# Final-block attention normalisation split between ScalarE and VectorE, with TensorE score and transpose work reordered in the block turns

A Trainium2 kernel in raw Bass, reviewed for correctness before it was run.

## The reference

~~~python
import numpy as np
import jax
import jax.numpy as jnp
def _softmax(x, axis=-1):
    return jax.nn.softmax(x, axis=axis)
def _gelu(x):
    return jax.nn.gelu(x, approximate=True)
def _silu(x):
    return jax.nn.silu(x)
def _sigmoid(x):
    return jax.nn.sigmoid(x)
def _layernorm(x, axis=-1, eps=1e-05):
    m = jnp.mean(x, axis=axis, keepdims=True)
    v = jnp.var(x, axis=axis, keepdims=True)
    return (x - m) / jnp.sqrt(v + eps)
def _scatter_add(tgt, idx, src, axis=0):
    return tgt.at[idx].add(src)
def _segment_sum(src, seg, n):
    return jax.ops.segment_sum(src, seg, n)
kernel_name = 'mk_recurrent_d1_jaxref_r8_d90832'
def setup_inputs(seed: int=0):
    np.random.seed(seed)
    _w = jnp.asarray
    def _L0_attn_setup():
        import jax, jax.numpy as jnp
        import numpy as np
        HID = 128
        RATIO = 4
        SELECT_K = 64
        WINDOW = 32
        N_HEADS = 16
        SCALE = 1.0 / np.sqrt(HID // N_HEADS)
        def _adjust(t, L):
            cur = t.shape[1]
            if cur < L:
                return jnp.pad(t, ((0, 0), (0, L - cur), (0, 0)))
            return t[:, :L]
        def _attend(x, Wq, bq, Wk, bk, Wv, bv):
            q = x @ Wq + bq
            k = x @ Wk + bk
            v = x @ Wv + bv
            s = jnp.einsum('...qd,...kd->...qk', q, k) * SCALE
            p = jax.nn.softmax(s, axis=-1)
            return jnp.einsum('...qk,...kd->...qd', p, v)
        key = jax.random.key(seed)
        ks = jax.random.split(key, 12)
        std = 0.02
        d = {'hidden_states': jax.random.normal(ks[0], (4, 512, HID), jnp.float32), 'Wq': jax.random.normal(ks[1], (HID, HID), jnp.float32) * std, 'bq': jnp.zeros((HID,), jnp.float32), 'Wk': jax.random.normal(ks[2], (HID, HID), jnp.float32) * std, 'bk': jnp.zeros((HID,), jnp.float32), 'Wv': jax.random.normal(ks[3], (HID, HID), jnp.float32) * std, 'bv': jnp.zeros((HID,), jnp.float32), 'Wo': jax.random.normal(ks[4], (3 * HID, HID), jnp.float32) * std, 'bo': jnp.zeros((HID,), jnp.float32), 'Wg': jax.random.normal(ks[5], (HID, 3), jnp.float32) * std, 'bg': jnp.zeros((3,), jnp.float32), 'Wc': jax.random.normal(ks[6], (RATIO * HID, HID), jnp.float32) * std, 'bc': jnp.zeros((HID,), jnp.float32), 'Ws': jax.random.normal(ks[7], (HID, 1), jnp.float32) * std, 'bs': jnp.zeros((1,), jnp.float32)}
        return d
    _L0_attn_in = _L0_attn_setup()
    def _L0_ffn_setup():
        import jax, jax.numpy as jnp
        import numpy as np
        HEADS = 8
        DIM = 128
        DIM_KEY = 64
        NUM_KEYS = 32
        TOPK = 16
        key = jax.random.key(seed)
        k1, k2, k3, k4, k5 = jax.random.split(key, 5)
        b, n = (4, 256)
        x = jax.random.normal(k1, (b, n, DIM), dtype=jnp.float32)
        Wq = jax.random.normal(k2, (2 * HEADS * DIM_KEY, DIM), dtype=jnp.float32) * 0.02
        keys = jax.random.normal(k3, (HEADS, NUM_KEYS, 2, DIM_KEY), dtype=jnp.float32)
        W_down = jax.random.normal(k4, (8192, DIM), dtype=jnp.float32)
        W_up = jax.random.normal(k5, (8192, DIM), dtype=jnp.float32)
        return {'x': x, 'Wq': Wq, 'keys': keys, 'W_down': W_down, 'W_up': W_up}
    _L0_ffn_in = _L0_ffn_setup()
    _d = {'L0_attn_hidden_states': _L0_attn_in['hidden_states'], 'L0_attn_Wq': _L0_attn_in['Wq'], 'L0_attn_bq': _L0_attn_in['bq'], 'L0_attn_Wk': _L0_attn_in['Wk'], 'L0_attn_bk': _L0_attn_in['bk'], 'L0_attn_Wv': _L0_attn_in['Wv'], 'L0_attn_bv': _L0_attn_in['bv'], 'L0_attn_Wo': _L0_attn_in['Wo'], 'L0_attn_bo': _L0_attn_in['bo'], 'L0_attn_Wg': _L0_attn_in['Wg'], 'L0_attn_bg': _L0_attn_in['bg'], 'L0_attn_Wc': _L0_attn_in['Wc'], 'L0_attn_bc': _L0_attn_in['bc'], 'L0_attn_Ws': _L0_attn_in['Ws'], 'L0_attn_bs': _L0_attn_in['bs'], 'L0_ffn_Wq': _L0_ffn_in['Wq'], 'L0_ffn_keys': _L0_ffn_in['keys'], 'L0_ffn_W_down': _L0_ffn_in['W_down'], 'L0_ffn_W_up': _L0_ffn_in['W_up']}
    _x0 = _d['L0_attn_hidden_states']
    _d['L0_attn_hidden_states'] = jax.random.normal(jax.random.fold_in(jax.random.key(seed), 1), (8, 512, 128), dtype=_x0.dtype)
    del _x0
    return _d
def reference(L0_attn_hidden_states, L0_attn_Wq, L0_attn_bq, L0_attn_Wk, L0_attn_bk, L0_attn_Wv, L0_attn_bv, L0_attn_Wo, L0_attn_bo, L0_attn_Wg, L0_attn_bg, L0_attn_Wc, L0_attn_bc, L0_attn_Ws, L0_attn_bs, L0_ffn_Wq, L0_ffn_keys, L0_ffn_W_down, L0_ffn_W_up):
    def _L0_attn_ref(hidden_states, Wq, bq, Wk, bk, Wv, bv, Wo, bo, Wg, bg, Wc, bc, Ws, bs):
        import jax, jax.numpy as jnp
        import numpy as np
        HID = 128
        RATIO = 4
        SELECT_K = 64
        WINDOW = 32
        N_HEADS = 16
        SCALE = 1.0 / np.sqrt(HID // N_HEADS)
        def _adjust(t, L):
            cur = t.shape[1]
            if cur < L:
                return jnp.pad(t, ((0, 0), (0, L - cur), (0, 0)))
            return t[:, :L]
        def _attend(x, Wq, bq, Wk, bk, Wv, bv):
            q = x @ Wq + bq
            k = x @ Wk + bk
            v = x @ Wv + bv
            s = jnp.einsum('...qd,...kd->...qk', q, k) * SCALE
            p = jax.nn.softmax(s, axis=-1)
            return jnp.einsum('...qk,...kd->...qd', p, v)
        B, L, H = hidden_states.shape
        gates = jax.nn.sigmoid(hidden_states @ Wg + bg)
        gates = gates / (gates.sum(-1, keepdims=True) + 1e-06)
        pad_c = -L % RATIO
        xc = jnp.pad(hidden_states, ((0, 0), (0, pad_c), (0, 0)))
        blocks = xc.reshape(B, -1, RATIO * H)
        compressed = blocks @ Wc + bc
        comp_out = _adjust(_attend(compressed, Wq, bq, Wk, bk, Wv, bv), L)
        k_eff = min(SELECT_K, L)
        scores = (hidden_states @ Ws + bs)[..., 0]
        _, idx = jax.lax.top_k(scores, k_eff)
        idx = jnp.sort(idx, axis=-1)
        selected = jnp.take_along_axis(hidden_states, idx[..., None], axis=1)
        sel_out = _adjust(_attend(selected, Wq, bq, Wk, bk, Wv, bv), L)
        W = min(WINDOW, L)
        pad_w = -L % W
        xw = jnp.pad(hidden_states, ((0, 0), (0, pad_w), (0, 0)))
        Lp = xw.shape[1]
        starts = np.arange(0, Lp - W + 1, W // 2)
        widx = starts[:, None] + np.arange(W)
        win = xw[:, widx]
        win_ctx = _attend(win, Wq, bq, Wk, bk, Wv, bv)
        win_out = _adjust(win_ctx.reshape(B, -1, H), L)
        combined = jnp.concatenate([comp_out * gates[..., 0:1], sel_out * gates[..., 1:2], win_out * gates[..., 2:3]], axis=-1)
        out = combined @ Wo + bo
        out = out * 0.5 + hidden_states * 0.5
        mu = out.mean(-1, keepdims=True)
        var = out.var(-1, keepdims=True)
        return (out - mu) * jax.lax.rsqrt(var + 1e-06)
    def _L0_ffn_ref(x, Wq, keys, W_down, W_up):
        import jax, jax.numpy as jnp
        import numpy as np
        HEADS = 8
        DIM = 128
        DIM_KEY = 64
        NUM_KEYS = 32
        TOPK = 16
        b, n, d = x.shape
        q = (x @ Wq.T).reshape(b, n, 2, HEADS, DIM_KEY).transpose(2, 0, 1, 3, 4)
        sim = jnp.einsum('pbnhd,hkpd->pbnhk', q, keys)
        sx, ix = jax.lax.top_k(sim[0], TOPK)
        sy, iy = jax.lax.top_k(sim[1], TOPK)
        all_scores = (sx[..., :, None] + sy[..., None, :]).reshape(b, n, HEADS, TOPK * TOPK)
        scores, pk_indices = jax.lax.top_k(all_scores, TOPK)
        wd = W_down[pk_indices]
        wu = W_up[pk_indices]
        h = jnp.einsum('bnd,bnhkd->bnhk', x, wd)
        h = jax.nn.gelu(h, approximate=False)
        h = h * jax.nn.softmax(scores, axis=-1)
        return jnp.einsum('bnhk,bnhkd->bnd', h, wu)
    x = L0_attn_hidden_states
    xn = _layernorm(x, axis=-1)
    s = _L0_attn_ref(xn, L0_attn_Wq, L0_attn_bq, L0_attn_Wk, L0_attn_bk, L0_attn_Wv, L0_attn_bv, L0_attn_Wo, L0_attn_bo, L0_attn_Wg, L0_attn_bg, L0_attn_Wc, L0_attn_bc, L0_attn_Ws, L0_attn_bs)
    g = _silu(_L0_ffn_ref(xn, L0_ffn_Wq, L0_ffn_keys, L0_ffn_W_down, L0_ffn_W_up))
    x = x + s * g
    return x
_drawn_inputs = setup_inputs
def setup_inputs(seed=0):
    import zlib
    import numpy as np
    out = dict(_drawn_inputs(seed))
    spreads = {'L0_attn_bq': (0.0, 0.8),
     'L0_attn_bk': (0.0, 0.8),
     'L0_attn_bv': (0.0, 0.8),
     'L0_attn_bo': (0.0, 0.1),
     'L0_attn_bg': (0.0, 0.8),
     'L0_attn_bc': (0.0, 0.8)}
    factors = {'L0_attn_Wq': 8.0,
     'L0_attn_Wk': 8.0,
     'L0_attn_Wv': 8.0,
     'L0_attn_Wo': 6.203,
     'L0_attn_Wg': 8.0,
     'L0_attn_Wc': 8.0,
     'L0_attn_Ws': 8.0}
    for name, (base, spread) in spreads.items():
        noise = np.random.default_rng([zlib.crc32(name.encode()), seed]).standard_normal(out[name].shape)
        drawn = base * np.exp(spread * noise) if base else spread * noise
        out[name] = jnp.asarray(drawn.astype(out[name].dtype))
    for name, factor in factors.items():
        out[name] = (out[name] * factor).astype(out[name].dtype)
    return out
~~~

## The kernel before

This version passed the check below.

Parts that the change does not touch are left out, as marked.

~~~python
from contextlib import ExitStack
import concourse.bass as bass
from concourse import mybir
from concourse.alu_op_type import AluOpType as ALU
F32 = mybir.dt.float32
BF16 = mybir.dt.bfloat16
ACT = mybir.ActivationFunctionType
AX_X = mybir.AxisListType.X
P = 128
RATIO = 4
SELECT_K = 64
WINDOW = 32
STEP_W = WINDOW // 2
N_HEADS = 16
COMP, SEL, WIN = range(3)
HEADS = 8
KEYS = 32
DKEY = 64
TOPK = 16
VECS = 2 * HEADS
SLOTS = 22
PAIRS = [(5, 0), (6, 0), (7, 0), (0, 7), (0, 6), (0, 5), (0, 4), (0, 3), (0, 2), (0, 1), (2, 0),
# ... lines 23 to 26 left out
CANDS = len(PAIRS)
THIRDS = CANDS - 1 - 2 * SLOTS
TWO = 2 * CANDS
# ... lines 30 to 49 left out
OUT_SCALE = 2 * 1e5
OWN = 64.0
TAKEN = -1e30
NO_SCORE = -3.3e38
STRUCK = -1e38
SPILL = 1e37
HALF_V = VECS // 2
HALF_H = HEADS // 2
EIGHTHS = KEYS // 4
PARTS = VECS * EIGHTHS
TIES = PARTS + VECS
def program(nc, x, wq, bq, wk, bk, wv, bv, wo, bo, wg, bg, wc, bc, ws, bs,
            ffn_wq, ffn_keys, ffn_down, ffn_up, out):
    B, L, D = x.shape
    assert D == P and L % P == 0 and B % 2 == 0
    TB = L // P
    TILES = B * TB
    BLOCKS = L // RATIO
    WPT = P // WINDOW
    WKEYS = STEP_W * (WPT - 1) + WINDOW
    WTOK = STEP_W * WPT * (TB - 1) + WKEYS
    CS = BLOCKS + SELECT_K
    LAST = 2
    SCALE = float((D // N_HEADS) ** -0.5)
    HK = HEADS * KEYS
    assert TB == 4 and BLOCKS == P and TB * WKEYS + CS <= 512 and 2 * HK <= 512
    ctx = ExitStack()
    with ctx:
        def sb(name, shape, dt=F32):
            return ctx.enter_context(nc.sbuf_tensor(name, shape, dt))
        def bank(name):
            return ctx.enter_context(nc.psum_tensor(name, [P, 512], F32))
        def sem(name):
            return ctx.enter_context(nc.semaphore(name))
# ... lines 84 to 93 left out
        last_c, last_f = sim_bank
        last_out = [out_bank, t_bank]
        ident = sb("ident", [P, P])
        ones_row = sb("ones_row", [1, TB * P])
# ... lines 98 to 174 left out
        spare = sb("spare", [P, TB, D])
        sq2, var2, rstd2, nmr2 = (sb(n, [P, TB]) for n in ("sq2", "var2", "rstd2", "nmr2"))
        s_norm = [sb(f"s_norm{i}", [P, TB, D]) for i in range(2)]
        top = [sb(f"top{i}", [P, VECS, TOPK]) for i in range(3)]
        above = sb("above", [P, VECS, KEYS], BF16)
# ... lines 180 to 202 left out
        st2 = sb("st2", [P, TB, 6])
        mv2 = sb("mv2", [P, TB, 2])
        c_sb = sb("c_sb", [TWO, L])
        actT = sb("actT", [TWO, L])
# ... lines 207 to 215 left out
        FWQ_DMAS, ZW_DMAS, DOWN_DMAS, LATE_DMAS = 2, 2 + 4, 2, 9 + 1 + 1
# ... lines 217 to 243 left out
        last_past, last_square, last_kept, last_wgt, blocks_scaled = (
            sem(n) for n in ("last_past", "last_square", "last_kept", "last_wgt", "blocks_scaled"))
        late_act, last_act, last_norm, last_step, last_done = (
            sem(n) for n in ("late_act", "last_act", "last_norm", "last_step", "last_done"))
        last_moments = [sem("last_moments0"), sem("last_moments1")]
        act_done, f_ready, tanh_done, f_out = sem("act_done"), sem("f_ready"), sem("tanh_done"), sem("f_out")
        sel_step, rankT_ready, rankT_out, pick_done = (
# ... lines 251 to 260 left out
        X_PARTS = [(0, 1), (1, 2), (2, 4), (4, B)]
        NORM_GROUPS = [(0, 1), (1, 2), (2, 4), (4, 6), (6, B)]
        POOL_NORMS = [1, 2, 4, 6]
        ACT_NORMS = [3, 5, 7]
        assert sorted([0] + POOL_NORMS + ACT_NORMS) == list(range(B))
        M_UNITS = 11
# ... lines 267 to 276 left out
        CONSTS, PLACES = 5 + WPT, 4
# ... lines 278 to 330 left out
        def _(pool):
# ... lines 332 to 405 left out
            def past_of(n):
# ... lines 407 to 409 left out
                nc.gpsimd.tensor_tensor(past[:, :, :], gap[n % 4][:, :, :],
                                        last8[n % 2][:, :, 7:8].to_broadcast([P, HEADS, CANDS]),
                                        ALU.subtract).then_inc(past_done, 1)
            def count_matrix():
                pool.wait_ge(ahead_done, 1)
# ... lines 415 to 483 left out
            def norm2(b):
                pool.wait_ge(squares2, b + 1)
                nc.gpsimd.tensor_scalar(var2[:, :], sq2[:, :], 1.0 / D, 4e-6, ALU.mult, ALU.add).then_inc(norm2_step, 1)
                pool.wait_ge(norm2_step, b + 1)
                nc.gpsimd.tensor_tensor(rstd2[:, :], var2[:, :], neg_half[:, 0:TB], ALU.pow).then_inc(norm2_ready, 1)
            def gate_silu(b):
                pool.wait_ge(f_out, b + 1)
# ... lines 491 to 493 left out
            def gate_attention(b):
                pool.wait_ge(y_step, 2 * b + 1)
                pool.wait_ge(s_done, b + 1)
                if b >= 1:
                    pool.wait_ge(y_done, b)
                nc.gpsimd.tensor_tensor(y3[:, :, :], y1[:, :, :], s_norm[b % 2][:, :, :],
                                        ALU.mult).then_inc(y_step, 1)
            def add_input(b):
# ... lines 502 to 505 left out
            def turn(n):
# ... lines 507 to 534 left out
                elif n < TILES - 1:
# ... lines 536 to 543 left out
                    if b >= 2:
                        add_input(b - 2)
                else:
                    past_of(n - 2)
                    weigh(n - 4)
# ... lines 549 to 585 left out
            def last_variances(k):
                t = slice(LAST * k, LAST * k + LAST)
                pool.wait_ge(last_moments[k], 2)
                nc.gpsimd.tensor_scalar(var2[:, t], mv2[:, t, 1], 1.0, 4e-6, ALU.mult, ALU.add).then_inc(last_moments[k], 1)
                pool.wait_ge(last_moments[k], 3)
                nc.gpsimd.tensor_tensor(rstd2[:, t], var2[:, t], neg_half[:, t], ALU.pow).then_inc(last_moments[k], 1)
            late_product()
            pool.wait_ge(s_done, B - 1)
# ... lines 594 to 597 left out
        def _(act):
# ... lines 599 to 656 left out
            for b in range(B):
                act.wait_ge(xt_full, b + 1)
                if b == 0:
                    nc.scalar.activation(xT_all[:, 0:P], scratch[0][:, 0:P], ACT.Copy).then_inc(xt_first, 1)
                    nc.scalar.activation(xT_all[:, P:L], scratch[0][:, P:L], ACT.Copy).then_inc(xt_out, 1)
                else:
                    nc.scalar.activation(xT_all[:, bass.ts(b, L)], scratch[b % 2][:, :], ACT.Copy).then_inc(xt_out, 1)
                if b == 0:
# ... lines 665 to 712 left out
            def unit(b, k, outs):
                act.wait_ge(unit_full, m_unit(b, k) + 1)
                for dst, cols, bias, scale in outs:
                    src = scratch[m_unit(b, k) % 2][0:dst.shape[0], cols:cols + dst.shape[1]]
                    if bias is None:
                        last = nc.scalar.activation(dst, src, ACT.Copy)
                    else:
                        last = nc.scalar.activation(dst, src, ACT.Identity, bias=bias[:, 0:1], scale=scale)
                last.then_inc(unit_out, 1)
# ... lines 722 to 727 left out
            def norm_attention(b):
# ... lines 729 to 731 left out
                for j in range(TB):
                    last = nc.scalar.activation(s_norm[b % 2][:, j, :], out_bank[:, bass.ts(j, D)], ACT.Copy,
                                                scale=rstd2[:, j:j + 1])
                last.then_inc(s_done, 1)
            def weights_out(b):
# ... lines 737 to 773 left out
            def last_tanh(k):
# ... lines 775 to 777 left out
                t = slice(LAST * k, LAST * k + LAST)
                f_v = (last_f if k else f_bank)[:, :].rearrange("p (t d) -> p t d", t=TB)[:, t, :]
                nc.scalar.activation(tanh_f[:, t, :], f_v, ACT.Tanh, scale=0.5).then_inc(f_out, 1)
            def last_norms(k):
                act.wait_ge(last_moments[k], 5)
                for j in range(LAST * k, LAST * k + LAST):
                    half = nc.scalar.activation(s_norm[(B - 1) % 2][:, j, :], last_out[k][:, bass.ts(j, D)], ACT.Identity,
                                                bias=nmr2[:, j:j + 1], scale=rstd2[:, j:j + 1])
                half.then_inc(last_norm, 1)
            def window_exps(b, tiles=range(TB)):
                act.wait_ge(max_done, b + 1)
# ... lines 789 to 810 left out
            def pick_matrix(b):
                if b == 0:
                    act.wait_ge(rankT_out, 1)
                    act.wait_ge(consts, CONSTS)
                else:
                    act.wait_ge(pick_done, b)
                for t in range(TB):
# ... lines 818 to 821 left out
            def turn(n):
# ... lines 823 to 848 left out
                elif j == 2:
# ... lines 850 to 856 left out
                    if b < B - 1:
                        unit(b, U_VW, [(vw[:, :], 0, bv_sb, 1.0)])
                    else:
                        unit(b, U_COMP, [(csT[:, 0:BLOCKS], 0, bc_sb, 1.0)])
                elif n < TILES - 1:
# ... lines 862 to 869 left out
                    unit(b, U_QK, [(qcs[:, :], 0, bqs_sb, SCALE), (kcs[:, :], CS, bk_sb, 1.0)])
                else:
                    take_topT(n - 1)
                    out_by_of(n - 3)
                    unit(b, U_SEL, [(csT[:, BLOCKS:CS], 0, None, 1.0)])
                    take_gaps(n - 1)
                    norm_attention(b - 1)
                    take_sides(n - 2)
                    take_topT(n)
                    unit(b, U_QK, [(qcs[:, :], 0, bqs_sb, SCALE), (kcs[:, :], CS, bk_sb, 1.0)])
                    exps(n - 3)
                    take_gaps(n)
            take_queries(0)
            take_topT(2)
            take_sides(0)
            unit(0, U_KW, [(kw[:, :], 0, bk_sb, 1.0)])
            take_gaps(2)
            take_masks()
            out_by_of(0)
            unit(0, U_VW, [(vw[:, :], 0, bv_sb, 1.0)])
            take_rank()
            pick_matrix(0)
            take_sides(1)
            unit(0, U_COMP, [(csT[:, 0:BLOCKS], 0, bc_sb, 1.0)])
            unit(0, U_SEL, [(csT[:, BLOCKS:CS], 0, None, 1.0)])
            exps(0)
            unit(0, U_QK, [(qcs[:, :], 0, bqs_sb, SCALE), (kcs[:, :], CS, bk_sb, 1.0)])
            for n in range(TB, TILES):
                turn(n)
            out_by_of(TILES - 3)
            unit(B - 1, U_VW, [(vw[:, :], 0, bv_sb, 1.0)])
            unit(B - 1, U_V, [(vcs[:, :], 0, bv_sb, 1.0)])
            window_exps(B - 1, range(LAST))
            take_sides(TILES - 2)
            window_exps(B - 1, range(LAST, TB))
            block_exps(B - 1)
            take_sides(TILES - 1)
            last_squares()
            take_window_values(B - 1)
            take_block_values(B - 1)
            exps(TILES - 3)
            take_window_probs(B - 1)
            take_block_probs(B - 1)
            last_exps(TILES - 2)
            last_exps(TILES - 1)
            late_tanh()
            last_tanh(0)
            last_norms(0)
            last_tanh(1)
            last_norms(1)
        @block.vector
        def _(dve):
            def stats_of(src, st, mv, counter, before, done):
                for j in range(TB):
                    last = nc.vector.bn_stats(st[:, j, :], src(j))
                last.then_inc(counter, 1)
                dve.wait_ge(counter, before + 1)
                for j in range(TB):
                    last = nc.vector.bn_aggr(mv[:, j, :], st[:, j, :])
                last.then_inc(done, 1)
            def row_stats(b):
                t = TB * b
                stats_of(lambda j: x_sb[:, t + j, :], st1[:, t:t + TB, :], mv1[:, t:t + TB, :], stats1, b, mean1)
            dve.wait_ge(consts, 2)
            for at, length, i, j, di, dj in pair_runs():
                last = nc.vector.tensor_tensor(rank_sum[:, :, at:at + length],
                                               bass.AP(ident, i, [[P, P], [2 * TOPK, HALF_H], [di, length]]),
                                               bass.AP(ident, TOPK + j, [[P, P], [2 * TOPK, HALF_H], [dj, length]]),
                                               ALU.add)
            last.then_inc(gaps_step, 1)
            nc.vector.tensor_tensor(rank_first[:, :], bass.AP(ident, 0, [[P, P], [2 * TOPK, HALF_H]]),
                                    bass.AP(ident, TOPK, [[P, P], [2 * TOPK, HALF_H]]), ALU.add).then_inc(gaps_step, 1)
            dve.wait_ge(x_in[0], 16)
            row_stats(0)
            dve.wait_ge(consts, 3)
            dve.wait_ge(keysT_ready, 1)
            for half in range(2):
                c = slice(half * DKEY, (half + 1) * DKEY)
                last = nc.vector.tensor_copy(keysT[c, :, half, :], f_bank[c, 0:HK].rearrange("p (h k) -> p h k", k=KEYS))
            last.then_inc(keysT_out, 1)
            dve.wait_ge(x_in[1], 16)
            row_stats(1)
            dve.wait_ge(norm1_ready, 1)
            for t in range(TB):
                last = nc.vector.tensor_scalar(xn_all[:, t, :], x_sb[:, t, :], rstd1[:, t:t + 1],
                                               nmr1[:, t:t + 1], ALU.mult, ALU.add)
            last.then_inc(xn_done[0], 1)
            dve.wait_ge(gaps_step, 2)
            nc.vector.tensor_tensor(gaps_of[:, :, :], rank_first[:, :].unsqueeze(2).to_broadcast([P, HALF_H, CANDS]),
                                    rank_sum[:, :, :], ALU.subtract).then_inc(gaps_of_done, 1)
            dve.wait_ge(x_in[2], 16)
            row_stats(2)
# ... lines 962 to 1001 left out
            def sum_above(n):
                dve.wait_ge(struck, n + 1)
                if counted_by_tensor(n):
                    dve.wait_ge(counted, n - TB + 1)
                    marks = sim_bank[n % 2][:, 0:PARTS].rearrange("p (v k) -> p v k", v=VECS)
                else:
                    marks = above[:, :, :]
                nc.vector.tensor_reduce(sim_bank[n % 2][:, PARTS:TIES], marks, AX_X, ALU.add
# ... lines 1010 to 1012 left out
            def spill_above(n):
                dve.wait_ge(summed_above, n + 1)
                nc.vector.scalar_tensor_tensor(tie_slots(n),
                                               sim_bank[n % 2][:, PARTS:TIES].unsqueeze(2).to_broadcast([P, VECS, 8]), 2.0,
                                               rank_row[:, 7:15].unsqueeze(1).to_broadcast([P, VECS, 8]),
                                               ALU.mult, ALU.subtract).then_inc(spill_done, 1)
            def put_ties(n):
                dve.wait_ge(spill_done, n + 1)
# ... lines 1021 to 1049 left out
            def select_tokens(n):
# ... lines 1051 to 1057 left out
                for r in range(SELECT_K // 8):
# ... lines 1059 to 1071 left out
                    dve.wait_ge(sel_step, k)
                    src, dst = dst, (sel_b if dst is sel_a else sel_a)
                k += 1
                chain(k, nc.vector.tensor_scalar(sel_mask[:, :], src[:, :], NO_SCORE, None, ALU.is_equal))
# ... lines 1076 to 1166 left out
            first_turns()
            for n in range(TB, TILES):
                turn(n)
            n, b = TILES - 1, B - 1
            def late_gelu():
                dve.wait_ge(c_ready, TILES - TB)
                dve.wait_ge(f_ready, B - 2)
                nc.vector.tensor_tensor(actT[:, :], geluT[:, bass.ts(B - 2, L)], c_bank[0:TWO, :],
                                        ALU.mult).then_inc(late_act, 1)
            def last_past_of(m):
                dve.wait_ge(last8_done, m + 1)
                dve.wait_ge(sideT_ready, m)
                nc.vector.tensor_tensor(past[:, :, :],
                                        t_bank[:, 0:HEADS * CANDS].rearrange("p (h c) -> p h c", c=CANDS),
                                        last8[m % 2][:, :, 7:8].to_broadcast([P, HEADS, CANDS]),
                                        ALU.subtract).then_inc(last_past, 1)
            def last_gelu(k):
                tiles = slice(LAST * k * P, (LAST * k + LAST) * P)
                bank = c_bank if k else last_c
                dve.wait_ge(c_ready, TILES - TB + LAST * (k + 1))
                if k == 0:
                    dve.wait_ge(f_ready, B - 1)
                nc.vector.tensor_tensor(actT[:, tiles], geluT[:, bass.ds(b * L + LAST * k * P, LAST * P)],
                                        bank[0:TWO, tiles], ALU.mult).then_inc(last_act, 1)
            def last_stats(k):
                tiles = range(LAST * k, LAST * k + LAST)
                if k == 0:
                    dve.wait_ge(half_out, 1)
                else:
                    dve.wait_ge(out_ready, B)
                for j in tiles:
                    last = nc.vector.bn_stats(st2[:, j, :], last_out[k][:, bass.ts(j, D)])
                last.then_inc(last_moments[k], 1)
                dve.wait_ge(last_moments[k], 1)
                for j in tiles:
                    last = nc.vector.bn_aggr(mv2[:, j, :], st2[:, j, :])
                last.then_inc(last_moments[k], 1)
            def last_means(k):
                t = slice(LAST * k, LAST * k + LAST)
                dve.wait_ge(last_moments[k], 4)
                nc.vector.scalar_tensor_tensor(nmr2[:, t], mv2[:, t, 0], -1.0, rstd2[:, t],
                                               ALU.mult, ALU.mult).then_inc(last_moments[k], 1)
            def last_weigh(m):
                dve.wait_ge(rden_done, m + 1)
                nc.vector.tensor_tensor(last_wgts[m % 2][:, :, :], last_prob[m % 2][:, :, :],
                                        last_rden[m % 2][:, :].unsqueeze(2).to_broadcast([P, HEADS, CANDS]),
                                        ALU.mult).then_inc(last_wgt, 1)
            def late_half():
                dve.wait_ge(f_ready, B - 1)
                dve.wait_ge(s_done, B - 1)
                dve.wait_ge(y_step, 2 * (B - 2))
                nc.vector.scalar_tensor_tensor(y1[:, :, :], last_f[:, :].rearrange("p (t d) -> p t d", t=TB), 0.5,
                                               s_norm[(B - 2) % 2][:, :, :], ALU.mult, ALU.mult).then_inc(y_step, 1)
            def keep_last(m):
                k = m - (TILES - LAST)
                dve.wait_ge(count_ready, m + 1)
                nc.vector.scalar_tensor_tensor(last_drop[k][:, :, :].rearrange("p h c -> p (h c)"),
                                               (t_bank if k else f_bank)[:, 0:HEADS * CANDS], OUT_SCALE,
                                               gap[m % 4][:, :, :].rearrange("p h c -> p (h c)"),
                                               ALU.mult, ALU.max).then_inc(last_kept, 1)
            def scale_blocks():
                dve.wait_ge(rinv_done, B)
                nc.vector.tensor_tensor(rgate[:, 0:TB], rinv[:, 0:TB],
                                        gates[:, WIN, :, bass.ds(b, 1)].rearrange("p t a -> p (t a)"), ALU.mult)
                nc.vector.tensor_tensor(rgate[:, TB:TB + 2], rinv[:, TB:TB + 2],
                                        gates[:, COMP:SEL + 1, 0, bass.ds(b, 1)].rearrange("p g a -> p (g a)"),
                                        ALU.mult).then_inc(rgate_done, 1)
                dve.wait_ge(rgate_done, B)
                nc.vector.tensor_scalar(p_cs[:, 0:BLOCKS], p_cs[:, 0:BLOCKS], rgate[:, TB:TB + 1], None, ALU.mult)
                nc.vector.tensor_scalar(p_cs[0:SELECT_K, BLOCKS:CS], p_cs[0:SELECT_K, BLOCKS:CS],
                                        rgate[0:SELECT_K, TB + 1:TB + 2], None, ALU.mult).then_inc(blocks_scaled, 1)
            def last_half(k):
                t = slice(LAST * k, LAST * k + LAST)
                dve.wait_ge(f_ready, B + k)
                dve.wait_ge(last_norm, k + 1)
                f_v = (last_f if k else f_bank)[:, :].rearrange("p (t d) -> p t d", t=TB)[:, t, :]
                nc.vector.scalar_tensor_tensor(half_f[:, t, :], f_v, 0.5, s_norm[b % 2][:, t, :],
                                               ALU.mult, ALU.mult).then_inc(last_step, 1)
            def last_finish(k):
                t = slice(LAST * k, LAST * k + LAST)
                dve.wait_ge(last_step, 2 * k + 1)
                dve.wait_ge(f_out, B + k)
                nc.vector.scalar_tensor_tensor(last_y[:, t, :], tanh_f[:, t, :], 1.0, half_f[:, t, :],
                                               ALU.add, ALU.mult).then_inc(last_step, 1)
                dve.wait_ge(last_step, 2 * k + 2)
                nc.vector.tensor_tensor(last_y[:, t, :], last_y[:, t, :],
                                        x_sb[:, TB * b + LAST * k:TB * b + LAST * (k + 1), :],
                                        ALU.add).then_inc(last_done, 1)
            late_gelu()
            maxima(b)
            gaps_of_pairs(n)
            gaps_of_thirds(n)
            last_gaps(n)
            last_past_of(n)
            invert_sums(n - 3)
            late_half()
            inverse_row_sums(b)
            scale_blocks()
            keep_last(n - 1)
            keep_last(n)
            invert_sums(n - 2)
            invert_sums(n - 1)
            invert_sums(n)
            last_weigh(n)
            last_stats(0)
            last_gelu(0)
            last_stats(1)
            last_gelu(1)
            last_means(0)
            last_means(1)
            last_half(0)
            last_finish(0)
            last_half(1)
            last_finish(1)
        @block.tensor
        def _(pe):
            mm = nc.tensor.matmul
            def keep_clock(count):
                for _ in range(count):
                    mm(t_bank[:, HEADS * CANDS:512], ident[:, :], ident[:, 0:512 - HEADS * CANDS], start=True, stop=True)
            def transpose_keys():
                pe.wait_ge(keys_in, 16)
                for t in range(2):
                    last = nc.tensor.transpose(f_bank[:, bass.ts(t, P)], keys_sb[:, t, :], ident[:, :])
                last.then_inc(keysT_ready, 1)
            def fold_weights():
                pe.wait_ge(fwq_in, 16 * FWQ_DMAS)
                pe.wait_ge(keysT_out, 1)
                for h in range(HEADS):
                    last = mm(sim_bank[1][:, bass.ts(h, 2 * KEYS)], fwq_sb[:, h, :],
                              keysT[:, h, :, :].rearrange("p s k -> p (s k)"), start=True, stop=True)
                last.then_inc(fold_ready, 1)
            def fill(u, after=None):
                if u >= 2:
                    pe.wait_ge(unit_out, u - 1)
                if after is not None:
                    pe.wait_ge(unit_out, after + 1)
                return scratch[u % 2]
            def transpose_rows(b):
                pe.wait_ge(xn_done[b % 2], b // 2 + 1)
                if b >= 2:
                    pe.wait_ge(xt_out, b - 1)
                for j in range(TB):
                    last = nc.tensor.transpose(scratch[b % 2][:, bass.ts(j, P)], xn_all[:, TB * b + j, :], ident[:, :])
                last.then_inc(xt_full, 1)
            def logits(b):
                pe.wait_ge(xt_out, b + 1)
                return mm(z_bank[0:4 * B, :], zw_rows[:, b, :, :].rearrange("p g r -> p (g r)"),
                          xT_all[:, bass.ts(b, L)], start=(b == 0), stop=(b == B - 1))
            def hidden(b):
                if b >= 2:
                    pe.wait_ge(side_out, b - 1)
                mm(side_bank[b % 2][0:TWO, :], downT[:, :], xT_all[:, bass.ts(b, L)],
                   start=True, stop=True).then_inc(side_full, 1)
            def scores(n):
                if n == 0:
                    pe.wait_ge(xt_first, 1)
                else:
                    pe.wait_ge(xt_out, n // TB + 1)
                if n >= 2:
# ... lines 1327 to 1350 left out
            def transpose_sides(n):
                if n < TILES - 1:
                    pe.wait_ge(past_done, n + 1)
                else:
                    pe.wait_ge(last_past, 1)
                dst = f_bank if n < TILES - 1 else t_bank
                if n == TILES - 1:
                    pe.wait_ge(slot_gap_done, 2 * TILES)
# ... lines 1359 to 1364 left out
            def count_places(n):
                pe.wait_ge(sideT_out, n + 1)
                if n < TILES - 1:
                    pe.wait_ge(square_done, n + 1)
                else:
                    pe.wait_ge(last_square, 1)
                dst, one, two = (f_bank, sideT, squareT) if n < TILES - 1 else (t_bank, last_sideT, last_squareT)
                for k in range(HEADS // 2):
                    o = dst[:, bass.ts(k, TWO)]
# ... lines 1374 to 1376 left out
            def expert_weights(n):
                dst = last_c if TILES - TB <= n < TILES - LAST else c_bank
                if n == TILES - TB:
                    pe.wait_ge(sim_used, TILES - 1)
# ... lines 1381 to 1385 left out
                if n < TILES - TB:
                    pe.wait_ge(wgt2_done, n + 1)
                    last = nc.tensor.transpose(o, wgt2[n % 2][:, :, :].rearrange("p h c -> p (h c)"), ident[:, :])
                else:
                    if n == TILES - TB:
                        pe.wait_ge(wgt4_done, n + 1)
                        w, heads = wgt4, HEADS // 2
                    elif n < TILES - 1:
                        pe.wait_ge(wgt_done, n + 1)
                        w, heads = (wgt if n < TILES - LAST else last_wgts)[n % 2], HEADS
                    else:
                        pe.wait_ge(last_wgt, 1)
                        w, heads = last_wgts[n % 2], HEADS
# ... lines 1399 to 1435 left out
            def project_values(b):
                o = fill(m_unit(b, U_V))
                mm(o[:, 0:CS], wv_sb[:, :], csT[:, :], start=True, stop=True).then_inc(unit_full, 1)
            def window_scores(b):
                pe.wait_ge(unit_out, m_unit(b, U_KW) + 1)
                if b == 0:
                    pe.wait_ge(gate_exp, 1)
                else:
                    pe.wait_ge(s_done, b)
                mm(s_bank[:, 0:TB * WKEYS], ident16[:, :], win_mask[:, :, :].rearrange("p g k -> p (g k)"),
                   start=True, stop=False)
                for g in range(TB):
                    k0 = g * WPT * STEP_W
                    mm(s_bank[:, bass.ts(g, WKEYS)], qw[:, bass.ts(g, P)], kw[:, k0:k0 + WKEYS],
                       start=False, stop=(g == TB - 1))
            def block_scores(b):
                pe.wait_ge(unit_out, m_unit(b, U_QK) + 1)
                c0 = TB * WKEYS
# ... lines 1454 to 1471 left out
                    last = nc.tensor.transpose(o[0:WKEYS, bass.ts(g, P)], p_win[:, g, :], ident[:, :])
                last.then_inc(unit_full, 1)
            def transpose_block_probs(b):
                if b == B - 1:
                    pe.wait_ge(blocks_scaled, 1)
                o = fill(m_unit(b, U_PTC))
                nc.tensor.transpose(o[:, 0:P], p_cs[:, 0:BLOCKS], ident[:, :])
                nc.tensor.transpose(o[0:SELECT_K, P:P + SELECT_K], p_cs[0:SELECT_K, BLOCKS:CS],
                                    ident[0:SELECT_K, 0:SELECT_K]).then_inc(unit_full, 1)
            def add_rows(k):
                j = LAST * k
                if k == 0:
                    pe.wait_ge(p_exp, B)
                else:
                    pe.wait_ge(last_kept, 2)
                mm(last_out[k][:, bass.ds(j * D, LAST * D)], ident[:, :],
                   xn_all[:, bass.ds(TILES - TB + j, LAST), :].rearrange("p t d -> p (t d)"), start=True, stop=False)
            def attention_out(b, tiles=range(TB)):
                if 0 in tiles:
                    pe.wait_ge(unit_out, m_unit(b, U_PTC) + 1)
                    if b >= 1:
                        pe.wait_ge(f_out, min(b, B - 2))
                    else:
                        pe.wait_ge(bo_put, 16 * TB)
                for j in tiles:
                    if b < B - 1:
                        o = out_bank[:, bass.ts(j, D)]
                        mm(o, xT_all[:, bass.ts(b * TB + j, P)], off_mean[:, :], start=True, stop=False)
                    else:
                        o = last_out[j // LAST][:, bass.ts(j, D)]
                    if j == 0:
                        mm(o, pT_cs[:, 0, :], vwc[:, 0, :], start=False, stop=False)
                        mm(o, pT_cs[0:SELECT_K, 1, :], vwc[0:SELECT_K, 1, :], start=False, stop=False)
                    last = mm(o, pT_win[:, j, :], vww[:, j, :], start=False,
                              stop=(b < B - 1 or j % LAST == LAST - 1))
                if TB - 1 in tiles:
                    last.then_inc(out_ready, 1)
                elif b == B - 1:
                    last.then_inc(half_out, 1)
            def turn(n):
                b, j = divmod(n, TB)
                if j == 0:
                    project_values(b - 1)
                    top_columns(n - 1)
                    if b >= 2:
                        window_scores(b - 1)
                    block_scores(b - 1)
                    count_above(n)
                    transpose_sides(n - 2)
                    pair_gaps(n - 1)
                    values_out(b - 1)
                    expert_weights(n - 4)
                    block_values_out(b - 1)
                    if n + 2 in tiles:
                        scores(n + 2)
                    count_places(n - 2)
                elif j == 1:
                    top_columns(n - 1)
                    if b >= 2:
                        experts_out(b - 2)
                    count_above(n)
                    transpose_window_probs(b - 1)
                    pair_gaps(n - 1)
                    transpose_block_probs(b - 1)
                    transpose_sides(n - 2)
                    project_window(b, U_QW, wq_sb)
                    project_window(b, U_KW, wk_sb)
                    expert_weights(n - 4)
                    if n + 2 in tiles:
                        scores(n + 2)
                    count_places(n - 2)
                elif j == 2:
                    attention_out(b - 1, range(2))
                    top_columns(n - 1)
                    attention_out(b - 1, range(2, TB))
                    count_above(n)
                    transpose_sides(n - 2)
                    pair_gaps(n - 1)
                    if b < B - 1:
                        project_window(b, U_VW, wv_sb)
                    else:
                        project_blocks(b, range(RATIO))
                    if n + 2 in tiles:
                        scores(n + 2)
                    expert_weights(n - 4)
                    count_places(n - 2)
                elif n < TILES - 1:
                    top_columns(n - 1)
                    project_selected(b)
                    count_above(n)
                    pair_gaps(n - 1)
                    transpose_sides(n - 2)
                    project_blocks(b, range(RATIO))
                    scores(n + 2)
                    project_pairs(b)
                    count_places(n - 2)
                    expert_weights(n - 4)
                else:
                    top_columns(n - 1)
                    project_selected(b)
                    pair_gaps(n - 1)
                    transpose_sides(n - 2)
                    project_pairs(b)
                    expert_weights(n - 4)
                    top_columns(n)
                    window_scores(b)
                    pair_gaps(n)
                    block_scores(b)
                    count_places(n - 2)
            def transpose_masks():
                pe.wait_ge(sel_step, 2 * (SELECT_K // 8) + 1)
                for t in range(TB):
                    last = mm(c_bank[:, bass.ts(t, B)], sel_mask[:, bass.ts(t, P)], ident16[0:B, 0:B],
                              start=True, stop=True)
                last.then_inc(maskT_ready, 1)
            def count_ranks():
                pe.wait_ge(maskT_out, 1)
                pe.wait_ge(up_to_step, 3)
                mm(c_bank[:, TILES:2 * TILES], up_to16[:, :], maskT[:, :], start=True, stop=False)
                for back in range(1, TB):
                    last = mm(c_bank[:, TILES + back * B:2 * TILES], ones16[:, :], maskT[:, 0:TILES - back * B],
                              start=False, stop=(back == TB - 1))
                last.then_inc(rankT_ready, 1)
            def expert_parts():
                pe.wait_ge(down_in, 16 * DOWN_DMAS)
                pe.wait_ge(expert_of_done, 1)
                pe.wait_ge(places, PLACES)
                for k in range(2):
                    mm(c_bank[:, 0:TWO], down_sb[:, k, :], expert_of[:, k, :], start=(k == 0), stop=(k == 1))
                for k in range(2):
                    mm(c_bank[0:TWO, P:P + TWO], part_id[:, k, 0:TWO], expert_of[:, k, :], start=(k == 0), stop=False)
                for k in range(2):
                    mm(c_bank[0:TWO, P:P + TWO], expert_of[:, k, :], part_neg[:, k, :], start=False, stop=(k == 1))
                for k in range(2):
                    last = mm(c_bank[0:TWO, 2 * P:3 * P], expert_of[:, k, :], wup_sb[:, k, :],
                              start=(k == 0), stop=(k == 1))
                last.then_inc(experts_ready, 1)
            def places_matrix():
# ... lines 1610 to 1673 left out
            count_places(1)
            window_scores(0)
            for n in range(TB, TILES):
                turn(n)
# ... lines 1678 to 1703 left out
_INS = ["L0_attn_hidden_states", "L0_attn_Wq", "L0_attn_bq", "L0_attn_Wk", "L0_attn_bk", "L0_attn_Wv",
        "L0_attn_bv", "L0_attn_Wo", "L0_attn_bo", "L0_attn_Wg", "L0_attn_bg", "L0_attn_Wc", "L0_attn_bc",
        "L0_attn_Ws", "L0_attn_bs", "L0_ffn_Wq", "L0_ffn_keys", "L0_ffn_W_down", "L0_ffn_W_up"]
def kernel(**inputs):
# ... lines 1708 to 1712 left out
    for name in _INS:
        a = np.ascontiguousarray(inputs[name])
        arrays[f"in_{name}"] = a
        args.append(nc.dram_tensor(f"in_{name}", a.shape, mybir.dt.from_np(a.dtype), kind="ExternalInput").ap())
    shape = inputs["L0_attn_hidden_states"].shape
    args.append(nc.dram_tensor("out_0", shape, F32, kind="ExternalOutput").ap())
# ... lines 1719 to 1722 left out
~~~

## The change

The change shortens the tail of the kernel and fills TensorE gaps in the steady turns. In the last block, ScalarE normalises the first two attention tiles before its tanh work. VectorE normalises the other two straight from PSUM as `(x - mean) * rstd`, which removes a step through `nmr2` and one ScalarE pass. In the turns, `window_scores` moves to the end of the preceding `j == 3` turn, and `block_scores` and `transpose_sides` move earlier in the `j == 0` turn.

~~~diff
--- before.py
+++ after.py
@@ -912,12 +912,11 @@
             take_block_probs(B - 1)
             last_exps(TILES - 2)
             last_exps(TILES - 1)
             late_tanh()
+            last_norms(0)
             last_tanh(0)
-            last_norms(0)
             last_tanh(1)
-            last_norms(1)
         @block.vector
         def _(dve):
             def stats_of(src, st, mv, counter, before, done):
                 for j in range(TB):
@@ -1205,8 +1204,14 @@
                 t = slice(LAST * k, LAST * k + LAST)
                 dve.wait_ge(last_moments[k], 4)
                 nc.vector.scalar_tensor_tensor(nmr2[:, t], mv2[:, t, 0], -1.0, rstd2[:, t],
                                                ALU.mult, ALU.mult).then_inc(last_moments[k], 1)
+            def norm_half(k):
+                dve.wait_ge(last_moments[k], 4)
+                for j in range(LAST * k, LAST * k + LAST):
+                    last = nc.vector.tensor_scalar(s_norm[b % 2][:, j, :], last_out[k][:, bass.ts(j, D)],
+                                                   mv2[:, j, 0:1], rstd2[:, j:j + 1], ALU.subtract, ALU.mult)
+                last.then_inc(last_moments[k], 1)
             def last_weigh(m):
                 dve.wait_ge(rden_done, m + 1)
                 nc.vector.tensor_tensor(last_wgts[m % 2][:, :, :], last_prob[m % 2][:, :, :],
                                         last_rden[m % 2][:, :].unsqueeze(2).to_broadcast([P, HEADS, CANDS]),
@@ -1237,9 +1242,12 @@
                                         rgate[0:SELECT_K, TB + 1:TB + 2], None, ALU.mult).then_inc(blocks_scaled, 1)
             def last_half(k):
                 t = slice(LAST * k, LAST * k + LAST)
                 dve.wait_ge(f_ready, B + k)
-                dve.wait_ge(last_norm, k + 1)
+                if k == 0:
+                    dve.wait_ge(last_norm, 1)
+                else:
+                    dve.wait_ge(last_moments[k], 5)
                 f_v = (last_f if k else f_bank)[:, :].rearrange("p (t d) -> p t d", t=TB)[:, t, :]
                 nc.vector.scalar_tensor_tensor(half_f[:, t, :], f_v, 0.5, s_norm[b % 2][:, t, :],
                                                ALU.mult, ALU.mult).then_inc(last_step, 1)
             def last_finish(k):
@@ -1272,9 +1280,9 @@
             last_gelu(0)
             last_stats(1)
             last_gelu(1)
             last_means(0)
-            last_means(1)
+            norm_half(1)
             last_half(0)
             last_finish(0)
             last_half(1)
             last_finish(1)
@@ -1510,15 +1518,13 @@
                     last.then_inc(half_out, 1)
             def turn(n):
                 b, j = divmod(n, TB)
                 if j == 0:
+                    block_scores(b - 1)
                     project_values(b - 1)
                     top_columns(n - 1)
-                    if b >= 2:
-                        window_scores(b - 1)
-                    block_scores(b - 1)
+                    transpose_sides(n - 2)
                     count_above(n)
-                    transpose_sides(n - 2)
                     pair_gaps(n - 1)
                     values_out(b - 1)
                     expert_weights(n - 4)
                     block_values_out(b - 1)
@@ -1563,8 +1569,10 @@
                     transpose_sides(n - 2)
                     project_blocks(b, range(RATIO))
                     scores(n + 2)
                     project_pairs(b)
+                    if b >= 1:
+                        window_scores(b)
                     count_places(n - 2)
                     expert_weights(n - 4)
                 else:
                     top_columns(n - 1)
~~~

## The check

The check is the build for the chip, then a run in the instruction-level simulator with its race detector on. The run must end, and the outputs must be finite and agree with the reference within bounds. The ways it can end:

A. it passes
B. a data race: two accesses to the same memory (SBUF, PSUM or DRAM) that nothing orders, a PSUM bank conflict among them
C. a semaphore race: a wait that different increments can meet, or an increment or clear that is not ordered with a wait and can change what the wait sees
D. deadlock or hang: instructions wait on each other for ever, whether the build finds the cycle, the simulator stops, or the run times out
E. NaN or inf turns up in an output or on the way
F. wrong values: finite, but they differ from the reference by more than the check allows
G. a read of memory that was never written or still holds another tile's data, or an access out of bounds
H. the build refuses the kernel: no space, an operand or instruction that the hardware rules do not allow, or a check of the builder such as low-precision accumulation
I. the chip stops the program with an error

## The review, before the run

**Least trusted place: the two readers of `f_bank` and `last_f` in the tail.**
- `last_tanh(k)` on ScalarE reads `f_v = (last_f if k else f_bank)`. `last_half(k)` on VectorE reads the same `f_v`, on all 128 partitions.
- Before, ScalarE ran `last_tanh(0)`, `last_norms(0)`, `last_tanh(1)`, `last_norms(1)`, and VectorE waited `last_norm, k + 1`. ScalarE is in order, so that wait also proved tanh k had finished with the bank.
- Now `last_norms(0)` comes first. `last_norm` reaches 1 before `last_tanh(0)` starts, and `last_half(0)` waits only for `f_ready >= B` and `last_norm >= 1`. Nothing orders its read of `f_bank` against the tanh read.
- The reverse order cannot be hidden in the omitted waits of `last_tanh`. In the old version a wait there on `last_half` would have deadlocked.
- For k = 1, `last_half(1)` waits `f_ready >= B + 1` and `last_moments[1] >= 5`, which VectorE itself raises. Earlier, `last_finish(0)` waited `f_out >= B`, which covers tanh 0 only. So `last_f` is also read by two engines with no order.
- The timing makes overlap likely. After `last_means(0)`, ScalarE runs two 128-column activations while VectorE runs the two `tensor_scalar`s of `norm_half(1)`, roughly 500 ns each. Then `last_tanh(0)` and `last_half(0)` start nearly together.
- The Trainium skill's page "PSUM — Partial Sum Buffer" says two engines on one bank and quadrant collide even when both only read. `last_finish` does wait `f_out`, but that comes after the read in `last_half`.
- The doubt is whether the detector counts read against read.

**`norm_half(1)`: safe.**
- `last_moments[1]` goes bn_stats 1, bn_aggr 2, var 3, rstd 4, `norm_half` 5. The waits are 1, 2, 3, 4 and 5.
- `(x - mean) * rstd` equals the old `x*rstd + nmr`. Both pointer scalars are fp32 `[P, 1]`.
- `nmr2[:, 2:4]` is no longer written, and its only reader, `last_norms(1)`, is gone.
- `s_norm[1]` tiles 2–3 are written by VectorE and tiles 0–1 by ScalarE, so they are disjoint. Block 5's old contents are finished: `late_half` already waited `s_done >= B - 1` and `y_step >= 2 * (B - 2)`.
- `last_norm` now ends at 1, and its only wait is for 1.
- `t_bank` is read after `last_stats(1)` waited `out_ready >= B`. VectorE now replaces ScalarE as its reader.

**`window_scores`: count and order hold.**
- The old `j == 0` turns issued blocks 1..6. The new `j == 3` turns with `n < TILES - 1` issue 1..6. Block 0 stays in the preamble and block 7 in the last turn.
- It still precedes `block_scores(b)`, so its `start=True` does not clear newer bits in the score bank.
- It waits `s_done >= b`, that is `norm_attention(b - 1)`. The last ScalarE turn places that call in `j == 3`, and the omitted lines have room for the same order. `project_pairs(b)`, which feeds the final `U_QK` unit of that turn, is issued first. A deadlock would need `norm_attention` to sit in the next turn.
- `qw` and `kw` are read earlier than before and overwritten by the same later units.

**The `j == 0` order: probably safe.**
- `block_scores(b - 1)` waits for `U_QK`, which ScalarE takes in the previous turn, before any `top_columns(n - 1)` work.
- `transpose_sides(n - 2)` now precedes `count_above(n)`. It needs `past_done >= n - 1`. The VectorE tail handles only tile 31's gaps, so tile n - 2's `last8` appears to belong to turn n - 1, before `sum_above(n)`.
- A cycle through the omitted ScalarE order remains possible but unlikely.

**Numerics, shapes, uninitialised reads:** nothing new. All slices match the old ones.

Chances: A 31, B 51, C 2, D 9, E 1, F 3, G 1, H 1, I 1.

Forecast: B

## The result

The version failed with a data race.

~~~text
PsumBankConflict: PSUM bank conflict (core 0): DVE READ(f_bank) and the earlier Activation READ(f_bank) both use PSUM bank 6, partitions 0-31, and nothing orders them: the earlier instruction is Activation instruction #709 and engine DVE is only synchronized with Activation instructions through #708. Two engines may not access one 2048-byte PSUM bank within the same 32-partition quadrant at the same time, reads included and whether or not their bytes overlap (here partitions 0-127 on Activation and 0-127 on DVE): the bank is one single-ported RAM per partition and the hardware does not arbitrate. On trn2 the NEFF runs to completion and NRT reports TRAINIUM_NC_ERROR_TYPE_PSUM_COLLISION (NRT_EXEC_COMPLETED_WITH_ERR, code 1004), a colliding read can return corrupted data and a colliding Activation or DVE write is mostly dropped; measured for every pairing of a PE write, an Activation read or write and a DVE read or write in one block, clean across quadrants and across banks. Order the two with a semaphore wait, or put them on different banks. (neuron-cc's scheduler fences such pairs, in a pass concourse does not run; Tile serializes the accesses to each PSUM bank.)
Prior Instruction I-2104 : ACT Activation wait:S[f_out]>=7 out=[dt.float32@tanh_f_set:[[512, 128], [1, 256]]] in=[dt.float32@f_bank_set:[[512, 128], [1, 256]], 0, 0.5, 0] func=ActivationFunctionType.Tanh  update:S[f_out]++1
Current Instruction I-4539 : DVE TensorScalarPtr wait:S[last_norm]>=1 out=[dt.float32@half_f_set:[[512, 128], [1, 256]]] in=[dt.float32@f_bank_set:[[512, 128], [1, 256]], 0.5, dt.float32@s_norm1_set:[[512, 128], [1, 256]]] op0=AluOpType.mult reverse0=False op1=AluOpType.mult reverse1=False apply_transpose=False is_tensor_scalar_addr=False is_scalar_tensor_tensor=True is_tensor_tensor_scan=False negate_second_output=False  update:S[last_step]++1
~~~

## The repair

A later version passed the same check. Against the failing version:

~~~diff
--- before.py
+++ after.py
@@ -1236,19 +1236,19 @@
                 nc.vector.tensor_tensor(rgate[:, TB:TB + 2], rinv[:, TB:TB + 2],
                                         gates[:, COMP:SEL + 1, 0, bass.ds(b, 1)].rearrange("p g a -> p (g a)"),
                                         ALU.mult).then_inc(rgate_done, 1)
                 dve.wait_ge(rgate_done, B)
                 nc.vector.tensor_scalar(p_cs[:, 0:BLOCKS], p_cs[:, 0:BLOCKS], rgate[:, TB:TB + 1], None, ALU.mult)
                 nc.vector.tensor_scalar(p_cs[0:SELECT_K, BLOCKS:CS], p_cs[0:SELECT_K, BLOCKS:CS],
                                         rgate[0:SELECT_K, TB + 1:TB + 2], None, ALU.mult).then_inc(blocks_scaled, 1)
             def last_half(k):
                 t = slice(LAST * k, LAST * k + LAST)
-                dve.wait_ge(f_ready, B + k)
+                dve.wait_ge(f_out, B + k)
                 if k == 0:
                     dve.wait_ge(last_norm, 1)
                 else:
                     dve.wait_ge(last_moments[k], 5)
                 f_v = (last_f if k else f_bank)[:, :].rearrange("p (t d) -> p t d", t=TB)[:, t, :]
                 nc.vector.scalar_tensor_tensor(half_f[:, t, :], f_v, 0.5, s_norm[b % 2][:, t, :],
                                                ALU.mult, ALU.mult).then_inc(last_step, 1)
             def last_finish(k):
                 t = slice(LAST * k, LAST * k + LAST)
~~~

## Why

**The fault.** In the last block, ScalarE and VectorE both read the same PSUM bank with nothing between them. `last_tanh(k)` reads `f_v = (last_f if k else f_bank)` for the tanh. `last_half(k)` reads the same `f_v` for `0.5 * f * s_norm`.

**What ordered them before.** ScalarE ran `last_tanh(0)`, `last_norms(0)`, `last_tanh(1)`, `last_norms(1)`. VectorE waited `dve.wait_ge(last_norm, k + 1)` before its read. The increment of `last_norm` came from a later ScalarE instruction than tanh k, so seeing it also covered tanh k. No wait named the tanh; the order came along with a wait for `s_norm`.

**What the change removed.** Two edits break this, one for each k.
- For k = 0, `last_norms(0)` moved above `last_tanh(0)`. `last_norm` now reaches 1 before that tanh is issued.
- For k = 1, `last_norms(1)` is gone. `last_half(1)` waits `last_moments[k], 5` instead, and VectorE itself raises that fifth count in `norm_half(1)`. It says nothing about `last_tanh(1)`.

The other wait, `f_ready, B + k`, by its name and use signals that the bank is filled; its increments are not printed. It lets the VectorE read start and does not order it against the tanh. The wait on `f_out` in `last_finish(k)` comes after the read in `last_half(k)`, too late to help.

**How the message follows.** The Activation instruction #709 is the tanh on `f_bank`, with `wait:S[f_out]>=7` and `update:S[f_out]++1`. With B = 8 that is `last_tanh(0)`, which takes `f_out` to 8. The VectorE instruction carries `wait:S[last_norm]>=1` and reads `f_bank`, so it is `last_half(0)`. VectorE is synchronised only through #708. That fits the last activation of `last_norms(0)`, the one that raises `last_norm`, directly before the tanh. The bank rule counts read against read, so the detector stops there.

**The repair.** One line changes: `dve.wait_ge(f_ready, B + k)` becomes `dve.wait_ge(f_out, B + k)`. `last_half(0)` now waits for `f_out` 8 and `last_half(1)` for 9, the values that the two tanhs produce. The VectorE read follows the ScalarE read in both banks.

This is a real order between the two accesses, not a silenced check. The direct wait on TensorE's fill is gone. That order must now come through the tanh, which reads the same filled bank, and the repaired version passed. The wait on `f_out` in `last_finish(k)` asks for the same value again and is now redundant.

**What had nothing to do with it.** The repair leaves alone the arithmetic and count of `norm_half(1)`, the move of `window_scores`, and the new order of `block_scores` and `transpose_sides`. The repaired version passed with all of them.

**Not settled.** The tool stopped at the first pair, so the same fault on `last_f` for k = 1 is read from the code and was not reported. Putting `last_norms(0)` back after `last_tanh(0)` would order only k = 0 and leave k = 1 open (not run). How far the two reads overlap in time is not shown.

## On a chip

It can do harm: the skill's PSUM page reports that a ScalarE read and a VectorE read of one bank and quadrant, when they overlap, raise `PSUM_COLLISION` (status 1004) and mostly return wrong data to the readers. Here both read all 128 partitions of `f_bank`. Whether they would overlap in a given run is not shown.

## The review in hindsight

The review found the fault and chose the right letter. The deciding step was to ask what the old wait on `last_norm` had carried besides `s_norm`: "ScalarE is in order, so that wait also proved tanh k had finished with the bank." It then checked the new ScalarE order for k = 0 and the new VectorE-raised count for k = 1. It also closed the reverse direction, by noting that a wait in `last_tanh` on `last_half` would have deadlocked the old version.

One flaw is real but small. It left "The doubt is whether the detector counts read against read" open and kept 31 for a pass. The check's own description puts a PSUM bank conflict under data races, and the page the review cites includes reads against reads, so that doubt could have been nearly closed.

The 9 on a deadlock, for which the review names the moved `window_scores` and the new `j == 0` order, did not come true: the repaired version keeps both and passed.

## What to carry to other kernels

Before moving an increment or replacing a wait, list every access the old wait covered through the engine's program order, not only the buffer it was named for. Here a wait for `s_norm` also kept two readers of a PSUM bank apart. Treat two reads of one PSUM bank and quadrant by different engines as a pair that needs an order, as the skill's PSUM page says. A count that the waiting engine raises itself adds no order against another engine beyond what the waiting engine had already waited for.
